# A change to a kernel

A Trainium2 kernel in raw Bass. Each change is traced through the code before it is run; then its result is given, and at the end why.

## The inputs

From the reference program:

~~~python
kernel_name = 'mk_gnn_resnorm_d1_gnn_r8_9a40d8'
~~~

The reference program's inputs, by name, type and shape:

~~~text
x: float32 [6250, 128]
src: int32 [100000]
dst: int32 [100000]
edge_type_6: int32 [100000]
node_type_3: int32 [6250]
L0_gnn_Wk: float32 [5, 3, 128, 128]
L0_gnn_Wq: float32 [5, 3, 128, 128]
L0_gnn_Wv: float32 [5, 3, 128, 128]
L0_gnn_Wa: float32 [5, 3, 128, 128]
L0_gnn_rel_pri: float32 [5, 4, 6]
L0_gnn_rel_att: float32 [5, 4, 6, 32, 32]
L0_gnn_rel_msg: float32 [5, 4, 6, 32, 32]
L0_gnn_skip: float32 [5, 3]
~~~

## The kernel

This version passes the check below. Parts that the changes do not touch are left out, as marked.

~~~python
from contextlib import ExitStack
import concourse.bass as bass
from concourse import mybir
F32 = mybir.dt.float32
BF16 = mybir.dt.bfloat16
I32 = mybir.dt.int32
ALU = mybir.AluOpType
ACT = mybir.ActivationFunctionType
AX = mybir.AxisListType.X
P = 128
N, E, D, H, HD = 6250, 100000, 128, 4, 32
NT, ET, L = 3, 6, 5
TILES = -(-N // P)
LAST = N - (TILES - 1) * P
CHUNKS = -(-E // P)
CB = -(-CHUNKS // P)
STEPS = CHUNKS + TILES - 1
QUADS = -(-STEPS // 4)
SP_ = 4 * QUADS
BS, BQ = 32, 8
BLOCKS = QUADS // BQ
assert BLOCKS * BQ == QUADS and BS * H == P and BS == 4 * BQ
RING = 2 * BQ
LAG = BQ + 4
ITERS = (QUADS - 2 * RING) // RING
assert QUADS == 2 * RING + ITERS * RING
TU = 8
TN = 13
TNS = -(-TILES // TN)
assert TN >= 8
TITERS = (TILES - 1 - 2 * TU) // TU
assert TILES == 2 * TU + TITERS * TU + 1
ROW = 2 * D
AW = D + H
BIG = 1.5e38
NO_DST = 30000.0
EPS = 1e-5
R4 = D // 32
def gnn(nc, x, src, dst, etype, ntype, Wk, Wq, Wv, Wa, pri, att, msg, skip, out):
    table = nc.dram_tensor("table", (TILES * P * ET, ROW), F32, kind="Internal").ap()
    table_tiles = table.rearrange("(t p e) c -> t p (e c)", p=P, e=ET)
    with ExitStack() as ctx:
        def sb(name, shape, dt=F32):
            return ctx.enter_context(nc.sbuf_tensor(name, shape, dt))
        def sem(name):
            return ctx.enter_context(nc.semaphore(name))
        ps = ctx.enter_context(nc.psum_tensor("ps", [P, 8, 512], F32))
        psf = ps[:].rearrange("p b c -> p (b c)")
        ident = sb("ident", [P, P])
# ... lines 50 to 69 left out
        tmask = sb("tmask", [P, TILES, NT])
        alpha = sb("alpha", [P, L, TILES])
# ... lines 72 to 74 left out
        wq = sb("wq", [P, NT, D])
        wv = sb("wv", [P, NT, D])
        wa = sb("wa", [P, NT, D])
        attw = sb("attw", [P, ET, D])
        msgw = sb("msgw", [P, ET, D])
        priw = sb("priw", [P, H, ET])
        h = sb("h", [P, TILES, D])
        qn = sb("qn", [P, TILES, D])
        acc_ = sb("acc", [P, TILES + 1, AW])
        acc = acc_[:, 0:TILES, :]
# ... lines 85 to 105 left out
        off = [0]
        def carve(*shape):
            n = 1
            for v in shape:
                n *= v
            v = flat[:, off[0]:off[0] + n]
            off[0] += n
            assert off[0] <= RING * 4 * ROW
            return v
        tab = carve(2, ET * ROW).rearrange("p (b e c) -> p b e c", b=2, e=ET)
        hm = carve(2, NT * D).rearrange("p (b t c) -> p b t c", b=2, t=NT)
        hmT = carve(2, NT * D).rearrange("p (b t c) -> p b t c", b=2, t=NT)
        kvT = carve(2, 2 * D).rearrange("p (b t c) -> p b t c", b=2, t=2)
        rden = carve(TILES, H).rearrange("p (t c) -> p t c", c=H)
        s_load = sem("graph_loaded")
        s_x = sem("x_loaded")
        s_pool0 = sem("constants_ready")
        s_pre = sem("prepare_dve")
        s_prepe = sem("prepare_pe")
        s_w = sem("weights_loaded")
        s_wa = sem("wa_loaded")
        s_phase = sem("phase_ends")
        s_held = sem("waits_held")
        s_hm = sem("masked_ready")
        s_tr = sem("transposed")
        s_hmT = sem("masked_transposed")
        s_kvq = sem("kvq_done")
        s_kvT = sem("kv_copied")
        s_qn = sem("q_copied")
        s_tabp = sem("table_products")
        s_tabk = sem("table_k_half")
        s_tabv = sem("table_v_half")
        s_tabst = [sem(f"table_stored{i}") for i in range(2)]
        s_hn = sem("normalised")
        s_g = sem("wa_product")
        s_h = sem("h_updated")
        s_gath = [sem(f"gathered{i}") for i in range(RING)]
# ... lines 143 to 157 left out
        def positions(eng, body):
            for k in range(RING):
                body(k, k, 0, k // BQ)
            with eng.Fori(0, ITERS) as it:
                for k in range(RING):
                    body(it * RING + (RING + k), k, it + 1, it * 2 + (2 + k // BQ))
            for q in range(QUADS - RING, QUADS + LAG + 1):
                body(q, q % RING, q // RING, q // BQ)
        def tiles(eng, body):
            for k in range(TU):
                body(k, k % 2, k // 2)
            with eng.Fori(0, TITERS) as it:
                for k in range(TU):
                    body(it * TU + (TU + k), k % 2, it * (TU // 2) + (TU + k) // 2)
            for k in range(TILES - TU - 1, TILES):
                body(k, k % 2, k // 2)
        def stores_before(l, b, pair):
            return (l * (TILES - TILES // 2 if b == 0 else TILES // 2) + pair) * 16
        def at(i, n=1):
            return bass.ds(i, n)
        def tiles_of(q, engine):
# ... lines 179 to 182 left out
        def is_first(v, n=1):
            return isinstance(v, int) and v < n
        def beyond(v, total=QUADS):
            return isinstance(v, int) and v >= total
        def summed(q):
            a = q - LAG
            return None if is_first(a, 0) or beyond(a) else a
        def piece(slot, n):
            k = slot % BQ
            return (None, None) if k > 3 or is_first(n) or beyond(n - 1, BLOCKS) else (k, n - 1)
        def is_last(v, total):
            return isinstance(v, int) and v == total - 1
        def hold(eng, semaphore, value):
            eng.wait_ge(semaphore, value)
            eng.sem_inc(s_held, 1)
        def end_phase(eng, number):
            eng.drain().then_inc(s_phase, 1)
            hold(eng, s_phase, 5 * number)
        PER = 3
        def number(l, k):
            return 2 + l * PER + k
        def layers(eng, edges_, output_, project_, last=None):
            end_phase(eng, 1)
            project_(0, 0)
            end_phase(eng, 2)
            def one(l):
                edges_(l)
                end_phase(eng, number(l, 1))
                output_(l)
                end_phase(eng, number(l, 2))
            with eng.Fori(0, L - 1) as l:
                one(l)
                project_(l + 1, 1)
                end_phase(eng, number(l, 3))
            one(L - 1)
            if last:
                last()
        def tr_base(l, out_):
            return l * (2 * TILES) + (TILES if out_ else 0)
        SM = 4
# ... lines 223 to 229 left out
        def prep_arrays():
            return ((dst_f.rearrange("p (k c) -> p k c", k=CB), 0),
                    (idx_f.rearrange("p (k c) -> p k c", k=CB), 1))
        def prep_sel(kb):
            return flat[:, 1024 + kb * SP_:1024 + (kb + 1) * SP_]
        def prep_dst():
            return step_dst
        block = ctx.enter_context(nc.Block())
        @block.sync
        def _(sp):
# ... lines 240 to 254 left out
            sp.dma_start(nt_raw[:, 0:TILES - 1],
                         ntype[0:(TILES - 1) * P].rearrange("(t p) -> p t", p=P),
                         allow_slow_non_contiguous=True).then_inc(s_load, 16)
            sp.dma_start(nt_raw[0:LAST, TILES - 1:TILES],
                         ntype[(TILES - 1) * P:N].rearrange("(p t) -> p t", t=1)).then_inc(s_load, 16)
            sp.dma_start(alpha[:, :, 0:NT], skip.rearrange("(o l) t -> o l t", o=1).broadcast_to((P, L, NT))
                         ).then_inc(s_load, 16)
            sp.dma_start(h[:, 0:TILES - 1, :], x[0:(TILES - 1) * P, :].rearrange("(t p) c -> p t c", p=P)
                         ).then_inc(s_x, 16)
            sp.dma_start(h[0:LAST, TILES - 1, :], x[(TILES - 1) * P:N, :]).then_inc(s_x, 16)
            sp.wait_ge(s_x, 32)
            def weights(l):
                for w, d in ((wk, Wk), (wq, Wq), (wv, Wv)):
                    for r in range(R4):
                        sp.dma_start(w[32 * r:32 * r + 32, :, :],
                                     d[at(l), :, r:D:R4, :].rearrange("l t i o -> (l i) t o")).then_inc(s_w, 16)
                for w, d in ((attw, att), (msgw, msg)):
                    for hh in range(H):
                        a, b = HD * hh, HD * hh + HD
                        sp.dma_start(w[a:b, :, a:b],
                                     d[at(l), hh, :, :, :].rearrange("l t i o -> (l i) t o")).then_inc(s_w, 16)
                sp.dma_start(priw[:], pri[at(l), :, :].broadcast_to((P, H, ET))).then_inc(s_w, 16)
            WN = 16 * (3 * R4 + 2 * H + 1)
            def wa_load(l):
                for r in range(R4):
                    sp.dma_start(wa[32 * r:32 * r + 32, :, :],
                                 Wa[at(l), :, r:D:R4, :].rearrange("l t i o -> (l i) t o")).then_inc(s_wa, 16)
            def edges_(l):
                wa_load(l)
                hold(sp, s_wa, l * (16 * R4) + 16 * R4)
                if not isinstance(l, int):
                    weights(l + 1)
                    hold(sp, s_w, l * WN + 2 * WN)
            def project_(l, later):
                def body(t, b, pair):
                    hold(sp, s_tabk, l * TILES + t + 1)
                    hold(sp, s_tabv, l * TILES + t + 1)
                    sp.dma_start(table_tiles[at(t), :, :].rearrange("t p c -> (t p) c"),
                                 tab[:, b].rearrange("p e c -> p (e c)")).then_inc(s_tabst[b], 16)
                tiles(sp, body)
                for b in range(2):
                    n = TILES - TILES // 2 if b == 0 else TILES // 2
                    hold(sp, s_tabst[b], l * (n * 16) + n * 16)
            sp.wait_ge(s_pool0, 3)
            weights(0)
            sp.wait_ge(s_w, WN)
            def last():
                xin = flat[:, 0:TILES * D].rearrange("p (t c) -> p t c", t=TILES)
                sp.dma_start(xin[:, 0:TILES - 1, :],
                             x[0:(TILES - 1) * P, :].rearrange("(t p) c -> p t c", p=P)).then_inc(s_x, 16)
                sp.dma_start(xin[0:LAST, TILES - 1, :], x[(TILES - 1) * P:N, :]).then_inc(s_x, 16)
                sp.wait_ge(s_h, L * TILES + 1)
                sp.dma_start(out[0:(TILES - 1) * P, :].rearrange("(t p) c -> p t c", p=P),
                             h[:, 0:TILES - 1, :]).then_inc(s_out, 16)
                sp.dma_start(out[(TILES - 1) * P:N, :], h[0:LAST, TILES - 1, :]).then_inc(s_out, 16)
                sp.wait_ge(s_out, 32)
            layers(sp, edges_, lambda l: None, project_, last)
        @block.gpsimd
        def _(pool):
            pool.memset(raw_dst[:, (CB - 1) * P:CB * P].bitcast(I32),
                        int(NO_DST)).then_inc(s_pool0, 1)
            pool.memset(raw_src[:, (CB - 1) * P:CB * P].bitcast(I32), 0)
            pool.memset(flat[:, (CB - 1) * P:CB * P].bitcast(I32), 0)
            pool.memset(attw[:], 0.0)
            pool.memset(msgw[:], 0.0)
            pool.memset(h[:, TILES - 1, :], 0.0)
            pool.memset(oh[:].rearrange("p a b c -> p (a b c)").bitcast(I32)[:, TILES - 1:TILES], 0)
            pool.drain().then_inc(s_pool0, 2)
# ... lines 323 to 330 left out
            pool.iota(iota_s, [[1, SP_]], base=0,
                      channel_multiplier=0, allow_small_or_imprecise_dtypes=True)
            pool.drain().then_inc(s_pool0, 1)
            def masked(source, t, b):
                pool.tensor_tensor(
                    hm[:, b].rearrange("p t (r i) -> p t r i", r=R4),
                    source.rearrange("p (t i r) -> p t r i", t=1, r=R4).broadcast_to((P, NT, R4, 32)),
                    tmask[:, at(t), :].rearrange("p a (t r i) -> p (a t) r i", r=1, i=1
                                                 ).broadcast_to((P, NT, R4, 32)), ALU.mult)
            def edges_(l):
                def body(q, slot, use, n):
                    if beyond(q):
                        return
                    if not is_first(q, RING):
                        hold(pool, s_wm, l * QUADS + q - (RING - 1))
                    half = slot // BQ
                    if is_first(q):
                        pool.tensor_copy(idx_now[:], idx[:, 0:2 * BS].rearrange("p (a c) -> p a c", a=2))
                        pool.drain()
                    if slot % BQ == 0 and not is_first(q, RING):
                        hold(pool, s_idx, l * (BLOCKS - 2) + n - 1)
                    for j in range(4):
                        c = 4 * (slot % BQ) + j
                        pool.indirect_dma_start(
                            out=rows[:, slot, j, :], out_offset=None, in_=table,
                            in_offset=bass.IndirectOffsetOnAxis(ap=idx_now[:, half, c:c + 1], axis=0)
                        ).then_inc(s_gath[slot], 16)
                positions(pool, body)
            def output_(l):
                def body(t, b, pair):
                    if is_first(t):
                        hold(pool, s_hn, l * TNS + 1)
                    elif not is_first(t, TU) and b == 0:
                        hold(pool, s_hn, l * TNS + TNS)
                    if not is_first(t, 2):
                        hold(pool, s_tr, tr_base(l, 1) + t - 1)
                    masked(acc[:, at(t), 0:D].rearrange("p a c -> p (a c)"), t, b)
                    pool.drain().then_inc(s_hm, 1)
                tiles(pool, body)
            def project_(l, later):
                def body(t, b, pair):
                    if not is_first(t, 2):
                        hold(pool, s_tr, tr_base(l, 0) + t - 1)
                    masked(h[:, at(t), :].rearrange("p a b -> p (a b)"), t, b)
                    pool.drain().then_inc(s_hm, 1)
                tiles(pool, body)
            layers(pool, edges_, output_, project_)
        @block.tensor
        def _(pe):
            cnt = prod[:, 0, 0:TILES]
            pe.wait_ge(s_pre, 1)
            pe.matmul(ps[0:TILES - 1, 0, 0:1], cnt[:, 1:TILES], ones[:, 0:1], start=True,
                      stop=True).then_inc(s_prepe, 1)
            pe.wait_ge(s_pre, 2)
            below = wmsg[:].rearrange("p a b c -> p (a b c)")[0:TILES - 1, 0:SP_]
# ... lines 386 to 409 left out
                if a == 0:
                    pe.matmul(ps[:, 7, 0:BLOCKS], prod[:, 1, P:2 * P], dloc[:, 0:BLOCKS * BS:BS], start=True, stop=True)
                pe.drain().then_inc(s_prepe, 1)
            def turn(l, out_):
                def go(t, b):
                    pe.wait_ge(s_hm, tr_base(l, out_) + t + 1)
                    if not is_first(t, 2):
                        pe.wait_ge(s_hmT, tr_base(l, out_) + t - 1)
                    for t3 in range(NT):
                        last = pe.transpose(ps[:, b, t3 * P:(t3 + 1) * P], hm[:, b, t3, :], ident[:])
                    last.then_inc(s_tr, 1)
                return go
            def project_(l, later):
                go = turn(l, 0)
                def products(t, b):
                    if not is_first(t):
                        pe.wait_ge(s_kvT, l * TILES + t)
                    if not is_first(t, 2):
                        pe.wait_ge(s_tabk, l * TILES + t - 1)
                        pe.wait_ge(s_tabv, l * TILES + t - 1)
                    o = 1 - b
                    for a, w in enumerate((attw, msgw)):
                        for k in range(2):
                            last = pe.matmul(ps[:, 4 + 2 * a + k, 0:3 * D], kvT[:, o, a, :],
                                             w[:, 3 * k:3 * k + 3, :].rearrange("p e c -> p (e c)"),
                                             start=True, stop=True)
                    last.then_inc(s_tabp, 1)
                def body(t, b, pair):
                    if is_first(t):
                        go(0, 0)
                    if not is_last(t, TILES):
                        go(t + 1, 1 - b)
                    pe.wait_ge(s_hmT, tr_base(l, 0) + t + 1)
                    if not is_first(t, 2):
                        pe.wait_ge(s_kvT, l * TILES + t - 1)
                        pe.wait_ge(s_qn, l * TILES + t - 1)
                    for a, w in enumerate((wk, wv)):
                        for t3 in range(NT):
                            pe.matmul(ps[:, 2 + b, a * P:(a + 1) * P], w[:, t3, :], hmT[:, b, t3, :],
                                      start=(t3 == 0), stop=(t3 == NT - 1))
                    for t3 in range(NT):
                        last = pe.matmul(ps[:, 2 + b, 2 * P:3 * P], hmT[:, b, t3, :], wq[:, t3, :],
                                         start=(t3 == 0), stop=(t3 == NT - 1))
                    last.then_inc(s_kvq, 1)
                    if not is_first(t):
                        products(t, b)
                    if is_last(t, TILES):
                        products(t + 1, 1 - b)
                tiles(pe, body)
            def output_(l):
                go = turn(l, 1)
                def body(t, b, pair):
                    if is_first(t):
                        go(0, 0)
                    if not is_last(t, TILES):
                        go(t + 1, 1 - b)
                    pe.wait_ge(s_hmT, tr_base(l, 1) + t + 1)
                    if not is_first(t, 2):
                        pe.wait_ge(s_h, l * TILES + t - 1)
                    for t3 in range(NT):
                        last = pe.matmul(ps[:, 2 + b, 0:D], hmT[:, b, t3, :], wa[:, t3, :],
                                         start=(t3 == 0), stop=(t3 == NT - 1))
                    last.then_inc(s_g, 1)
                tiles(pe, body)
            def edges_(l):
                def turn_onehot(q, b, pair):
                    pe.wait_ge(s_oh[b], l * (QUADS // 2) + pair + 1)
                    if not is_first(q):
                        pe.wait_ge(s_ohT, l * QUADS + q)
                    pb = ps[:, 0, :].bitcast(BF16)
                    for j in range(4):
                        last = pe.transpose(pb[:, j * P:(j + 1) * P], oh[:, b, j, :], identb[:])
                    last.then_inc(s_ohp, 1)
                def softmax_piece(k, n, par):
                    g = l * (SM * BLOCKS) + SM * n
                    if k == 0:
                        if not is_first(n):
                            hold(pe, s_smd, g)
                        hold(pe, s_dot, l * QUADS + BQ * n + BQ)
                        pe.transpose(ps[:, 1, 0:P], score[:, par, :], ident[:]).then_inc(s_smp, 1)
                    if k == 1:
                        hold(pe, s_smd, g + 1)
                        pe.matmul(ps[0:H, 1, 0:2 * BS], same_head[:], ends[:].rearrange("p e s -> p (e s)"),
                                  start=True, stop=True).then_inc(s_smp, 1)
                    if k == 2:
                        hold(pe, s_smd, g + 2)
                        pe.matmul(ps[:, 1, 2 * BS:4 * BS], same_headT[:], carry[:].rearrange("p e s -> p (e s)"),
                                  start=True, stop=True).then_inc(s_smp, 1)
                    if k == 3:
                        hold(pe, s_sme, l * BLOCKS + n + 1)
                        pe.transpose(ps[:, 1, P:2 * P], aT[:], ident[:])
                        pe.matmul(ps[:, 1, 2 * P:2 * P + H], ones[0:H, :], fade4[:, 1, :],
                                  start=True, stop=True).then_inc(s_smp, 1)
                def body(q, slot, use, n):
                    b = slot % 2
                    if is_first(q):
                        turn_onehot(0, 0, 0)
                    if not beyond(q + 1):
                        turn_onehot(q + 1, 1 - b, use * (RING // 2) + (slot + 1) // 2)
                    if not beyond(q):
                        ts = tiles_of(q, mybir.EngineType.PE)
                        pe.wait_ge(s_ohT, l * QUADS + q + 1)
                        if not is_first(q, 2):
                            pe.wait_ge(s_dot, l * QUADS + q - 1)
                        for j in range(4):
                            last = pe.matmul(ps[:, 2 + b, j * P:(j + 1) * P], ohT[:, b, j, :],
                                             qn[:, at(ts[j]), :].rearrange("p a c -> p (a c)"),
                                             start=True, stop=True)
                        last.then_inc(s_qe, 1)
                    a = summed(q)
                    if a is not None:
                        ta = tiles_of(a, mybir.EngineType.PE)
                        pe.wait_ge(s_ohf, l * QUADS + a + 1)
                        pe.wait_ge(s_wm, l * QUADS + a + 1)
                        if not is_first(a, 2):
                            pe.wait_ge(s_add, l * QUADS + a - 1)
                        for i in range(2):
                            bank = ps[:, 4 + 2 * b + i, :]
                            pe.matmul(bank[:, AW:2 * AW], identb[:], zeros[:], start=True, stop=True)
                            pe.matmul(bank[:, 0:AW], ohf[:, b, 2 * i, :], wmsg[:, b, 2 * i, :],
                                      start=False, stop=True, skip_group_check=True)
                            on = nc.s_assert_within(
                                ta[2 * i + 1] - ta[2 * i], 0, 1,
                                skip_runtime_bounds_check_because="a step moves on by one tile at most")
                            last = pe.matmul(bank[:, at(on * AW, AW)],
                                             ohf[:, b, 2 * i + 1, :], wmsg[:, b, 2 * i + 1, :],
                                             start=False, stop=True, skip_group_check=True)
                        last.then_inc(s_agg, 1)
                    k, m = piece(slot, n)
                    if k is not None:
                        softmax_piece(k, m, 1 - slot // BQ)
                positions(pe, body)
            layers(pe, edges_, output_, project_)
        @block.scalar
        def _(act):
            def copied(l, out_):
                def body(t, b, pair):
                    act.wait_ge(s_tr, tr_base(l, out_) + t + 1)
                    if not is_first(t, 2):
                        act.wait_ge(s_g if out_ else s_kvq, l * TILES + t - 1)
                    act.copy(hmT[:, b].rearrange("p a c -> p (a c)"), ps[:, b, 0:NT * P]).then_inc(s_hmT, 1)
                return body
            def project_(l, later):
                turned = copied(l, 0)
                def v_half(t, b, pair):
                    act.wait_ge(s_tabp, l * TILES + t + 1)
                    if not is_first(t, 2):
                        act.wait_ge(s_tabst[b], stores_before(l, b, pair))
                    act.copy(tab[:, b, :, D:ROW].rearrange("p (k e) c -> p k e c", k=2),
                             ps[:, 6:8, 0:3 * D].rearrange("p k (e c) -> p k e c", e=3)).then_inc(s_tabv, 1)
                def body(t, b, pair):
                    if is_first(t):
                        turned(0, 0, 0)
                    if not is_last(t, TILES):
                        turned(t + 1, 1 - b, None)
                    act.wait_ge(s_kvq, l * TILES + t + 1)
                    if not is_first(t, 2):
                        act.wait_ge(s_tabp, l * TILES + t - 1)
                    act.copy(kvT[:, b].rearrange("p a c -> p (a c)"), ps[:, 2 + b, 0:2 * P]).then_inc(s_kvT, 1)
                    if not is_first(t):
                        v_half(t - 1, 1 - b, pair - 1 + b)
                    if is_last(t, TILES):
                        v_half(t, b, pair)
                tiles(act, body)
            def edges_(l):
                squares = prod[:, 1, :].bitcast(BF16).rearrange("p (u c) -> p u c", u=2)
                def onehot(out_, q, b, turn, used=None):
                    if isinstance(q, int):
                        act.drain()
                    for j in range(4):
                        act.activation(squares[:, turn % 2, j * P:(j + 1) * P], iota_n[:], ACT.Square,
                                       bias=dloc[:, at(4 * q + j)], scale=-1.0)
                    act.drain()
                    if used is not None:
                        act.wait_ge(s_agg, used)
                    return act.activation(out_[:, b].rearrange("p s c -> p (s c)"), squares[:, turn % 2, :],
                                          ACT.Relu, bias=ones[:, 0:1], scale=-1.0)
                def body(q, slot, use, n):
                    b = slot % 2
                    turn = 3 * (slot // 2)
                    if is_first(q):
                        onehot(oh, 0, 0, 1).then_inc(s_oh[0], 1)
                    if not beyond(q):
                        act.wait_ge(s_ohp, l * QUADS + q + 1)
                        if not is_first(q, 2):
                            act.wait_ge(s_qe, l * QUADS + q - 1)
                        act.copy(ohT[:, b].rearrange("p s c -> p (s c)"),
                                 ps[:, 0, :].bitcast(BF16)[:, 0:4 * P]).then_inc(s_ohT, 1)
                    k, m = piece(slot, n)
                    if k == 3:
                        act.wait_ge(s_smd, l * (SM * BLOCKS) + SM * m + 3)
                        act.activation(fade4[:, 1, :], fade4[:, 0, :], ACT.Exp)
                        act.activation(aT[:], aT[:], ACT.Exp).then_inc(s_sme, 1)
                    if b == 0 and not beyond(q + 2):
                        onehot(oh, q + 2, b, turn).then_inc(s_oh[b], 1)
                    a = summed(q + 1)
                    if a is not None:
                        onehot(ohf, a, 1 - b, turn + 1 + b, None if is_first(a, 2) else l * QUADS + a - 1).then_inc(s_ohf, 1)
                positions(act, body)
            act.wait_ge(s_load, 16 * 12)
            act.activation(beta[:, :, 0:NT], alpha[:, :, 0:NT], ACT.Exp, scale=-1.0).then_inc(s_act, 1)
            def last():
                act.wait_ge(s_smd, L * SM * BLOCKS + 1)
                act.activation(prod[:, 0, 0:TILES], prod[:, 1, 0:TILES], ACT.Sqrt).then_inc(s_act, 1)
            layers(act, edges_, lambda l: tiles(act, copied(l, 1)), project_, last)
        @block.vector
        def _(dve):
            f2 = "p a b c -> p (a b c)"
# ... lines 618 to 652 left out
            def two(v):
                return v.rearrange("p (k c) -> p k c", k=2)
# ... lines 655 to 667 left out
            def repeated(v):
                return v[:, 0:4 * QUADS].rearrange("p (s h) -> p s h", h=1).broadcast_to((P, 4 * QUADS, H))
# ... lines 670 to 676 left out
            def to_cap(o, v):
                return dve.tensor_scalar(o, v, 2 * BIG, -BIG, ALU.mult, ALU.add)
# ... lines 679 to 694 left out
            def by_block(v):
                return v[:, 0:4 * QUADS].rearrange("p (n s) -> p n s", s=BS)
            dve.tensor_tensor(join_fwd[:, :, 1:BS + 1], by_block(one), by_block(join), ALU.min)
            dve.tensor_tensor(join_bwd[:], one, join[:, 1:SP_ + 1], ALU.min)
            NB = BLOCKS * P
# ... lines 700 to 741 left out
            dve.tensor_scalar(beta[:], alpha[:], -1.0, 1.0, ALU.mult, ALU.add)
            def project_(l, later):
                dve.tensor_scalar(priw[:], priw[:], float(HD) ** -0.5, None, ALU.mult)
                dve.drain()
                def k_half(t, b, pair):
                    dve.wait_ge(s_tabp, l * TILES + t + 1)
                    if not is_first(t, 2):
                        dve.wait_ge(s_tabst[b], stores_before(l, b, pair))
                    for k in range(2):
                        last = dve.tensor_tensor(
                            tab[:, b, 3 * k:3 * k + 3, 0:D].rearrange("p e (h c) -> p e h c", h=H),
                            ps[:, 4 + k, 0:3 * D].rearrange("p (e h c) -> p e h c", e=3, h=H),
                            priw[:, :, 3 * k:3 * k + 3].rearrange("p h (e c) -> p e h c", c=1
                                                                 ).broadcast_to((P, 3, H, HD)), ALU.mult)
                    last.then_inc(s_tabk, 1)
                def body(t, b, pair):
                    dve.wait_ge(s_kvq, l * TILES + t + 1)
                    dve.wait_ge(s_kvT, l * TILES + t + 1)
                    dve.tensor_copy(qn[:, at(t), :].rearrange("p a c -> p (a c)"),
                                    ps[:, 2 + b, 2 * P:3 * P]).then_inc(s_qn, 1)
                    if not is_first(t):
                        k_half(t - 1, 1 - b, pair - 1 + b)
                    if is_last(t, TILES):
                        k_half(t, b, pair)
                tiles(dve, body)
            def output_(l):
                dve.tensor_scalar(rden, acc[:, :, D:AW], 0.5, None, ALU.max)
                dve.drain()
                dve.reciprocal(rden, rden)
                dve.drain()
                for a in range(0, TILES, TN):
                    z = min(a + TN, TILES)
                    rows_ = acc[:, a:z, 0:D].rearrange("p t (h c) -> p t h c", h=H)
                    dve.tensor_tensor(rows_, rows_,
                                      rden[:, a:z, :].rearrange("p t (h c) -> p t h c", c=1
                                                                ).broadcast_to((P, z - a, H, HD)),
                                      ALU.mult).then_inc(s_hn, 1)
                dve.tensor_tensor(h[:], h[:], beta[:, at(l), :].rearrange("p a (t c) -> p (a t) c", c=1
                                                                          ).broadcast_to((P, TILES, D)), ALU.mult)
                dve.drain()
                def body(t, b, pair):
                    hrow = h[:, at(t), :].rearrange("p a c -> p (a c)")
                    dve.wait_ge(s_g, l * TILES + t + 1)
                    dve.scalar_tensor_tensor(out=hrow, in0=ps[:, 2 + b, 0:D],
                                             scalar=alpha[:, at(l), at(t)].rearrange("p a b -> p (a b)"),
                                             in1=hrow, op0=ALU.mult, op1=ALU.add).then_inc(s_h, 1)
                tiles(dve, body)
            def edges_(l):
                def onehot(q, b):
                    for j in range(4):
                        last = dve.tensor_scalar(oh[:, b, j, :], iota_nb[:], dloc[:, at(4 * q + j)], None,
                                                 ALU.is_equal)
                    return last
# ... lines 795 to 849 left out
                def body(q, slot, use, n):
# ... lines 851 to 867 left out
                    if slot % BQ == 2 and not is_first(n) and not beyond(n + 1, BLOCKS):
                        dve.tensor_copy(idx_now[:, 1 - slot // BQ, :], idx[:, at((n + 1) * BS, BS)]).then_inc(s_idx, 1)
                    if b == 1 and not beyond(q + 2):
                        dve.wait_ge(s_ohp, l * QUADS + q + 1)
# ... lines 872 to 937 left out
_INS = ['x', 'src', 'dst', 'edge_type_6', 'node_type_3', 'L0_gnn_Wk', 'L0_gnn_Wq', 'L0_gnn_Wv', 'L0_gnn_Wa',
        'L0_gnn_rel_pri', 'L0_gnn_rel_att', 'L0_gnn_rel_msg', 'L0_gnn_skip']
def kernel(**inputs):
# ... lines 941 to 946 left out
    for name in _INS:
        a = _np.ascontiguousarray(inputs[name])
        arrays[f"in_{name}"] = a
        args.append(nc.dram_tensor(f"in_{name}", a.shape, _mybir.dt.from_np(a.dtype), kind="ExternalInput").ap())
    args.append(nc.dram_tensor("out_0", (N, D), _mybir.dt.float32, kind="ExternalOutput").ap())
# ... lines 952 to 955 left out
~~~

## The check

Each version is built for the chip and then run in the instruction-level simulator with its race detector on. The run must end, and the outputs must be finite and agree with the reference within bounds. A version can fail by a data race, a semaphore race, a deadlock, NaN or inf, wrong values, a read of memory that it has not written, or a refusal by the build. The simulator fills memory that was never written with NaN and refuses most reads of bytes that still belong to an earlier tile.

## Change 1, to the kernel above

~~~diff
--- before.py
+++ after.py
@@ -25,9 +25,6 @@
 ITERS = (QUADS - 2 * RING) // RING
 assert QUADS == 2 * RING + ITERS * RING
 TU = 8
-TN = 13
-TNS = -(-TILES // TN)
-assert TN >= 8
 TITERS = (TILES - 1 - 2 * TU) // TU
 assert TILES == 2 * TU + TITERS * TU + 1
 ROW = 2 * D
@@ -75,8 +72,8 @@
         wq = sb("wq", [P, NT, D])
         wv = sb("wv", [P, NT, D])
         wa = sb("wa", [P, NT, D])
-        attw = sb("attw", [P, ET, D])
-        msgw = sb("msgw", [P, ET, D])
+        attw = sb("attw", [P, ET, HD])
+        msgw = sb("msgw", [P, ET, HD])
         priw = sb("priw", [P, H, ET])
         h = sb("h", [P, TILES, D])
         qn = sb("qn", [P, TILES, D])
@@ -113,10 +110,13 @@
             assert off[0] <= RING * 4 * ROW
             return v
         tab = carve(2, ET * ROW).rearrange("p (b e c) -> p b e c", b=2, e=ET)
-        hm = carve(2, NT * D).rearrange("p (b t c) -> p b t c", b=2, t=NT)
         hmT = carve(2, NT * D).rearrange("p (b t c) -> p b t c", b=2, t=NT)
         kvT = carve(2, 2 * D).rearrange("p (b t c) -> p b t c", b=2, t=2)
+        staged = carve(2, D).rearrange("p (b c) -> p b c", b=2)
+        aggT = carve(2, D).rearrange("p (b c) -> p b c", b=2)
         rden = carve(TILES, H).rearrange("p (t c) -> p t c", c=H)
+        share = carve(TILES, NT).rearrange("p (t c) -> p t c", c=NT)
+        type_row = carve(TILES, P)
         s_load = sem("graph_loaded")
         s_x = sem("x_loaded")
         s_pool0 = sem("constants_ready")
@@ -126,17 +126,20 @@
         s_wa = sem("wa_loaded")
         s_phase = sem("phase_ends")
         s_held = sem("waits_held")
-        s_hm = sem("masked_ready")
+        s_types = sem("types_loaded")
+        s_hm = sem("staged_ready")
         s_tr = sem("transposed")
         s_hmT = sem("masked_transposed")
         s_kvq = sem("kvq_done")
         s_kvT = sem("kv_copied")
         s_qn = sem("q_copied")
         s_tabp = sem("table_products")
+        s_tabk1 = sem("table_k_heads_01")
+        s_tabv1 = sem("table_v_heads_23")
         s_tabk = sem("table_k_half")
         s_tabv = sem("table_v_half")
         s_tabst = [sem(f"table_stored{i}") for i in range(2)]
-        s_hn = sem("normalised")
+        s_hn = sem("denominators_ready")
         s_g = sem("wa_product")
         s_h = sem("h_updated")
         s_gath = [sem(f"gathered{i}") for i in range(RING)]
@@ -268,10 +271,10 @@
                     for r in range(R4):
                         sp.dma_start(w[32 * r:32 * r + 32, :, :],
                                      d[at(l), :, r:D:R4, :].rearrange("l t i o -> (l i) t o")).then_inc(s_w, 16)
-                for w, d in ((attw, att), (msgw, msg)):
-                    for hh in range(H):
-                        a, b = HD * hh, HD * hh + HD
-                        sp.dma_start(w[a:b, :, a:b],
+                for hh in range(H):
+                    a, b = HD * hh, HD * hh + HD
+                    for w, d in ((attw, att), (msgw, msg)):
+                        sp.dma_start(w[a:b, :, :],
                                      d[at(l), hh, :, :, :].rearrange("l t i o -> (l i) t o")).then_inc(s_w, 16)
                 sp.dma_start(priw[:], pri[at(l), :, :].broadcast_to((P, H, ET))).then_inc(s_w, 16)
             WN = 16 * (3 * R4 + 2 * H + 1)
@@ -279,13 +282,26 @@
                 for r in range(R4):
                     sp.dma_start(wa[32 * r:32 * r + 32, :, :],
                                  Wa[at(l), :, r:D:R4, :].rearrange("l t i o -> (l i) t o")).then_inc(s_wa, 16)
+            def types_load():
+                whole = (TILES - 1) * P
+                sp.dma_start(type_row[:, 0:whole].bitcast(I32),
+                             ntype[0:whole].rearrange("(o n) -> o n", o=1).broadcast_to((P, whole))
+                             ).then_inc(s_types, 16)
+                sp.dma_start(type_row[:, whole:N].bitcast(I32),
+                             ntype[whole:N].rearrange("(o n) -> o n", o=1).broadcast_to((P, LAST))
+                             ).then_inc(s_types, 16)
             def edges_(l):
                 wa_load(l)
                 hold(sp, s_wa, l * (16 * R4) + 16 * R4)
                 if not isinstance(l, int):
                     weights(l + 1)
                     hold(sp, s_w, l * WN + 2 * WN)
+            def output_(l):
+                if not isinstance(l, int):
+                    types_load()
             def project_(l, later):
+                if not later:
+                    types_load()
                 def body(t, b, pair):
                     hold(sp, s_tabk, l * TILES + t + 1)
                     hold(sp, s_tabv, l * TILES + t + 1)
@@ -308,15 +324,13 @@
                              h[:, 0:TILES - 1, :]).then_inc(s_out, 16)
                 sp.dma_start(out[(TILES - 1) * P:N, :], h[0:LAST, TILES - 1, :]).then_inc(s_out, 16)
                 sp.wait_ge(s_out, 32)
-            layers(sp, edges_, lambda l: None, project_, last)
+            layers(sp, edges_, output_, project_, last)
         @block.gpsimd
         def _(pool):
             pool.memset(raw_dst[:, (CB - 1) * P:CB * P].bitcast(I32),
                         int(NO_DST)).then_inc(s_pool0, 1)
             pool.memset(raw_src[:, (CB - 1) * P:CB * P].bitcast(I32), 0)
             pool.memset(flat[:, (CB - 1) * P:CB * P].bitcast(I32), 0)
-            pool.memset(attw[:], 0.0)
-            pool.memset(msgw[:], 0.0)
             pool.memset(h[:, TILES - 1, :], 0.0)
             pool.memset(oh[:].rearrange("p a b c -> p (a b c)").bitcast(I32)[:, TILES - 1:TILES], 0)
             pool.drain().then_inc(s_pool0, 2)
@@ -331,12 +345,6 @@
             pool.iota(iota_s, [[1, SP_]], base=0,
                       channel_multiplier=0, allow_small_or_imprecise_dtypes=True)
             pool.drain().then_inc(s_pool0, 1)
-            def masked(source, t, b):
-                pool.tensor_tensor(
-                    hm[:, b].rearrange("p t (r i) -> p t r i", r=R4),
-                    source.rearrange("p (t i r) -> p t r i", t=1, r=R4).broadcast_to((P, NT, R4, 32)),
-                    tmask[:, at(t), :].rearrange("p a (t r i) -> p (a t) r i", r=1, i=1
-                                                 ).broadcast_to((P, NT, R4, 32)), ALU.mult)
             def edges_(l):
                 def body(q, slot, use, n):
                     if beyond(q):
@@ -357,21 +365,22 @@
                         ).then_inc(s_gath[slot], 16)
                 positions(pool, body)
             def output_(l):
+                hold(pool, s_hn, l + 1)
                 def body(t, b, pair):
-                    if is_first(t):
-                        hold(pool, s_hn, l * TNS + 1)
-                    elif not is_first(t, TU) and b == 0:
-                        hold(pool, s_hn, l * TNS + TNS)
                     if not is_first(t, 2):
                         hold(pool, s_tr, tr_base(l, 1) + t - 1)
-                    masked(acc[:, at(t), 0:D].rearrange("p a c -> p (a c)"), t, b)
+                    pool.tensor_tensor(staged[:, b, :].rearrange("p (r h c) -> p h c r", r=R4, h=H),
+                                       acc[:, at(t), 0:D].rearrange("p a (h c r) -> p (a h) c r", h=H, r=R4),
+                                       rden[:, at(t), :].rearrange("p a (h c r) -> p (a h) c r", c=1, r=1
+                                                                   ).broadcast_to((P, H, HD // R4, R4)), ALU.mult)
                     pool.drain().then_inc(s_hm, 1)
                 tiles(pool, body)
             def project_(l, later):
                 def body(t, b, pair):
                     if not is_first(t, 2):
                         hold(pool, s_tr, tr_base(l, 0) + t - 1)
-                    masked(h[:, at(t), :].rearrange("p a b -> p (a b)"), t, b)
+                    pool.tensor_copy(staged[:, b, :].rearrange("p (r i) -> p r i", r=R4),
+                                     h[:, at(t), :].rearrange("p a (i r) -> p r (a i)", r=R4))
                     pool.drain().then_inc(s_hm, 1)
                 tiles(pool, body)
             layers(pool, edges_, output_, project_)
@@ -410,28 +419,23 @@
                 if a == 0:
                     pe.matmul(ps[:, 7, 0:BLOCKS], prod[:, 1, P:2 * P], dloc[:, 0:BLOCKS * BS:BS], start=True, stop=True)
                 pe.drain().then_inc(s_prepe, 1)
-            def turn(l, out_):
+            def project_(l, later):
                 def go(t, b):
-                    pe.wait_ge(s_hm, tr_base(l, out_) + t + 1)
-                    if not is_first(t, 2):
-                        pe.wait_ge(s_hmT, tr_base(l, out_) + t - 1)
-                    for t3 in range(NT):
-                        last = pe.transpose(ps[:, b, t3 * P:(t3 + 1) * P], hm[:, b, t3, :], ident[:])
-                    last.then_inc(s_tr, 1)
-                return go
-            def project_(l, later):
-                go = turn(l, 0)
+                    if not is_first(t, 2):
+                        pe.wait_ge(s_hmT, tr_base(l, 0) + t - 1)
+                    pe.wait_ge(s_hm, tr_base(l, 0) + t + 1)
+                    pe.transpose(ps[:, b, 0:P], staged[:, b, :], ident[:]).then_inc(s_tr, 1)
                 def products(t, b):
-                    if not is_first(t):
-                        pe.wait_ge(s_kvT, l * TILES + t)
+                    o = 1 - b
+                    pe.wait_ge(s_kvT, l * TILES + t)
                     if not is_first(t, 2):
                         pe.wait_ge(s_tabk, l * TILES + t - 1)
                         pe.wait_ge(s_tabv, l * TILES + t - 1)
-                    o = 1 - b
                     for a, w in enumerate((attw, msgw)):
-                        for k in range(2):
-                            last = pe.matmul(ps[:, 4 + 2 * a + k, 0:3 * D], kvT[:, o, a, :],
-                                             w[:, 3 * k:3 * k + 3, :].rearrange("p e c -> p (e c)"),
+                        for hh in range(H):
+                            last = pe.matmul(ps[:, 4 + hh, a * ET * HD:(a + 1) * ET * HD],
+                                             kvT[HD * hh:HD * hh + HD, o, a, :],
+                                             w[HD * hh:HD * hh + HD, :, :].rearrange("p e c -> p (e c)"),
                                              start=True, stop=True)
                     last.then_inc(s_tabp, 1)
                 def body(t, b, pair):
@@ -457,7 +461,11 @@
                         products(t + 1, 1 - b)
                 tiles(pe, body)
             def output_(l):
-                go = turn(l, 1)
+                def go(t, b):
+                    if not is_first(t, 2):
+                        pe.wait_ge(s_hmT, tr_base(l, 1) + t - 1)
+                    pe.wait_ge(s_hm, tr_base(l, 1) + t + 1)
+                    pe.transpose(ps[:, b, 0:P], staged[:, b, :], ident[:]).then_inc(s_tr, 1)
                 def body(t, b, pair):
                     if is_first(t):
                         go(0, 0)
@@ -466,10 +474,8 @@
                     pe.wait_ge(s_hmT, tr_base(l, 1) + t + 1)
                     if not is_first(t, 2):
                         pe.wait_ge(s_h, l * TILES + t - 1)
-                    for t3 in range(NT):
-                        last = pe.matmul(ps[:, 2 + b, 0:D], hmT[:, b, t3, :], wa[:, t3, :],
-                                         start=(t3 == 0), stop=(t3 == NT - 1))
-                    last.then_inc(s_g, 1)
+                    pe.matmul(ps[:, 2 + b, 0:NT * D], aggT[:, b, :], wa[:].rearrange("p t c -> p (t c)"),
+                              start=True, stop=True).then_inc(s_g, 1)
                 tiles(pe, body)
             def edges_(l):
                 def turn_onehot(q, b, pair):
@@ -542,34 +548,35 @@
             layers(pe, edges_, output_, project_)
         @block.scalar
         def _(act):
-            def copied(l, out_):
-                def body(t, b, pair):
-                    act.wait_ge(s_tr, tr_base(l, out_) + t + 1)
-                    if not is_first(t, 2):
-                        act.wait_ge(s_g if out_ else s_kvq, l * TILES + t - 1)
-                    act.copy(hmT[:, b].rearrange("p a c -> p (a c)"), ps[:, b, 0:NT * P]).then_inc(s_hmT, 1)
-                return body
             def project_(l, later):
-                turned = copied(l, 0)
                 def v_half(t, b, pair):
                     act.wait_ge(s_tabp, l * TILES + t + 1)
                     if not is_first(t, 2):
                         act.wait_ge(s_tabst[b], stores_before(l, b, pair))
-                    act.copy(tab[:, b, :, D:ROW].rearrange("p (k e) c -> p k e c", k=2),
-                             ps[:, 6:8, 0:3 * D].rearrange("p k (e c) -> p k e c", e=3)).then_inc(s_tabv, 1)
+                    def heads(a):
+                        return act.copy(tab[:, b, :, D + a * HD:D + (a + 2) * HD].rearrange("p e (h c) -> p h e c", h=2),
+                                        ps[:, 4 + a:6 + a, ET * HD:2 * ET * HD].rearrange("p h (e c) -> p h e c", e=ET))
+                    heads(2).then_inc(s_tabv1, 1)
+                    act.wait_ge(s_tabk1, l * TILES + t + 1)
+                    heads(0).then_inc(s_tabv, 1)
                 def body(t, b, pair):
-                    if is_first(t):
-                        turned(0, 0, 0)
-                    if not is_last(t, TILES):
-                        turned(t + 1, 1 - b, None)
                     act.wait_ge(s_kvq, l * TILES + t + 1)
                     if not is_first(t, 2):
                         act.wait_ge(s_tabp, l * TILES + t - 1)
                     act.copy(kvT[:, b].rearrange("p a c -> p (a c)"), ps[:, 2 + b, 0:2 * P]).then_inc(s_kvT, 1)
+                    act.copy(qn[:, at(t), :].rearrange("p a c -> p (a c)"),
+                             ps[:, 2 + b, 2 * P:3 * P]).then_inc(s_qn, 1)
                     if not is_first(t):
                         v_half(t - 1, 1 - b, pair - 1 + b)
                     if is_last(t, TILES):
                         v_half(t, b, pair)
+                tiles(act, body)
+            def output_(l):
+                def body(t, b, pair):
+                    act.wait_ge(s_tr, tr_base(l, 1) + t + 1)
+                    if not is_first(t, 2):
+                        act.wait_ge(s_g, l * TILES + t - 1)
+                    act.copy(aggT[:, b, :], ps[:, b, 0:P]).then_inc(s_hmT, 1)
                 tiles(act, body)
             def edges_(l):
                 squares = prod[:, 1, :].bitcast(BF16).rearrange("p (u c) -> p u c", u=2)
@@ -611,7 +618,7 @@
             def last():
                 act.wait_ge(s_smd, L * SM * BLOCKS + 1)
                 act.activation(prod[:, 0, 0:TILES], prod[:, 1, 0:TILES], ACT.Sqrt).then_inc(s_act, 1)
-            layers(act, edges_, lambda l: tiles(act, copied(l, 1)), project_, last)
+            layers(act, edges_, output_, project_, last)
         @block.vector
         def _(dve):
             f2 = "p a b c -> p (a b c)"
@@ -742,23 +749,36 @@
             dve.tensor_scalar(beta[:], alpha[:], -1.0, 1.0, ALU.mult, ALU.add)
             def project_(l, later):
                 dve.tensor_scalar(priw[:], priw[:], float(HD) ** -0.5, None, ALU.mult)
-                dve.drain()
+                dve.memset(type_row[:, N:TILES * P].bitcast(I32), 0)
+                dve.drain()
+                hold(dve, s_types, l * 32 + 32)
+                def masked(t, b):
+                    dve.wait_ge(s_tr, tr_base(l, 0) + t + 1)
+                    if not is_first(t, 2):
+                        dve.wait_ge(s_kvq, l * TILES + t - 1)
+                    types = type_row[:, at(t * P, P)].bitcast(I32)
+                    for t3 in range(NT):
+                        last = dve.scalar_tensor_tensor(out=hmT[:, b, t3, :], in0=types, scalar=float(t3),
+                                                        in1=ps[:, b, 0:P], op0=ALU.is_equal, op1=ALU.mult)
+                    last.then_inc(s_hmT, 1)
                 def k_half(t, b, pair):
                     dve.wait_ge(s_tabp, l * TILES + t + 1)
                     if not is_first(t, 2):
                         dve.wait_ge(s_tabst[b], stores_before(l, b, pair))
-                    for k in range(2):
-                        last = dve.tensor_tensor(
-                            tab[:, b, 3 * k:3 * k + 3, 0:D].rearrange("p e (h c) -> p e h c", h=H),
-                            ps[:, 4 + k, 0:3 * D].rearrange("p (e h c) -> p e h c", e=3, h=H),
-                            priw[:, :, 3 * k:3 * k + 3].rearrange("p h (e c) -> p e h c", c=1
-                                                                 ).broadcast_to((P, 3, H, HD)), ALU.mult)
-                    last.then_inc(s_tabk, 1)
+                    def heads(a):
+                        return dve.tensor_tensor(
+                            tab[:, b, :, a * HD:(a + 2) * HD].rearrange("p e (h c) -> p h e c", h=2),
+                            ps[:, 4 + a:6 + a, 0:ET * HD].rearrange("p h (e c) -> p h e c", e=ET),
+                            priw[:, a:a + 2, :].rearrange("p h (e c) -> p h e c", c=1
+                                                          ).broadcast_to((P, 2, ET, HD)), ALU.mult)
+                    heads(0).then_inc(s_tabk1, 1)
+                    dve.wait_ge(s_tabv1, l * TILES + t + 1)
+                    heads(2).then_inc(s_tabk, 1)
                 def body(t, b, pair):
-                    dve.wait_ge(s_kvq, l * TILES + t + 1)
-                    dve.wait_ge(s_kvT, l * TILES + t + 1)
-                    dve.tensor_copy(qn[:, at(t), :].rearrange("p a c -> p (a c)"),
-                                    ps[:, 2 + b, 2 * P:3 * P]).then_inc(s_qn, 1)
+                    if is_first(t):
+                        masked(0, 0)
+                    if not is_last(t, TILES):
+                        masked(t + 1, 1 - b)
                     if not is_first(t):
                         k_half(t - 1, 1 - b, pair - 1 + b)
                     if is_last(t, TILES):
@@ -766,25 +786,25 @@
                 tiles(dve, body)
             def output_(l):
                 dve.tensor_scalar(rden, acc[:, :, D:AW], 0.5, None, ALU.max)
+                dve.tensor_tensor(share, tmask[:], alpha[:, at(l), :].rearrange("p a (t c) -> p (a t) c", c=1
+                                                                                ).broadcast_to((P, TILES, NT)),
+                                  ALU.mult)
                 dve.drain()
                 dve.reciprocal(rden, rden)
-                dve.drain()
-                for a in range(0, TILES, TN):
-                    z = min(a + TN, TILES)
-                    rows_ = acc[:, a:z, 0:D].rearrange("p t (h c) -> p t h c", h=H)
-                    dve.tensor_tensor(rows_, rows_,
-                                      rden[:, a:z, :].rearrange("p t (h c) -> p t h c", c=1
-                                                                ).broadcast_to((P, z - a, H, HD)),
-                                      ALU.mult).then_inc(s_hn, 1)
+                dve.drain().then_inc(s_hn, 1)
                 dve.tensor_tensor(h[:], h[:], beta[:, at(l), :].rearrange("p a (t c) -> p (a t) c", c=1
                                                                           ).broadcast_to((P, TILES, D)), ALU.mult)
                 dve.drain()
                 def body(t, b, pair):
                     hrow = h[:, at(t), :].rearrange("p a c -> p (a c)")
                     dve.wait_ge(s_g, l * TILES + t + 1)
-                    dve.scalar_tensor_tensor(out=hrow, in0=ps[:, 2 + b, 0:D],
-                                             scalar=alpha[:, at(l), at(t)].rearrange("p a b -> p (a b)"),
-                                             in1=hrow, op0=ALU.mult, op1=ALU.add).then_inc(s_h, 1)
+                    for t3 in range(NT):
+                        last = dve.scalar_tensor_tensor(out=hrow, in0=ps[:, 2 + b, t3 * D:(t3 + 1) * D],
+                                                        scalar=share[:, at(t), t3:t3 + 1].rearrange("p a b -> p (a b)"),
+                                                        in1=hrow, op0=ALU.mult, op1=ALU.add)
+                        if t3 < NT - 1:
+                            dve.drain()
+                    last.then_inc(s_h, 1)
                 tiles(dve, body)
             def edges_(l):
                 def onehot(q, b):
~~~

### Trace

1. The diff, in order.
- Constants: `TN`, `TNS` and an assert go.
- `attw`, `msgw` shrink from [P, 6, 128] to [P, 6, 32].
- Carves: `hm` goes; `staged`, `aggT`, `share`, `type_row` arrive in `flat`.
- Semaphores: `s_types`, `s_tabk1`, `s_tabv1` are new; `s_hn` changes meaning.
- sync: weight DMAs fill [32, 6, 32] pieces; `types_load` runs in `project_(0,0)` and looped `output_`.
- gpsimd: two memsets go; `masked` becomes a scaled, permuted write (output) or copy (project) into `staged`.
- tensor: one transpose per tile into bank b; products are 32-row matmuls into banks 4..7; output is one 384-column matmul.
- scalar: takes over `qn`, splits the V copy in two, writes `aggT`.
- vector: masks during evacuation into `hmT`, splits the K half, builds `share`, adds three terms to `h`.

2. Space. TILES = 49. Words: tab 3072, hmT 768, kvT 512, staged 256, aggT 256, rden 196, share 147, type_row 6272, total 11479. The assert allows 16·4·256 = 16384. The named tensors shrink, so SBUF does not grow.

3. Does the larger carve cover live bytes? `type_row` lies at words 5207..11478. Gathers over all 16 slots start at once in `edges_`, and `end_phase(eng, 1)` separates preparation from `project_(0,0)`. In `output_`, `types_load` touches only `type_row`, disjoint from rden, share, staged and aggT. Lines 85 to 105 are left out, so other aliases are not visible.

4. Count of `s_types`. `project_(0,0)` adds 32, and the vector engine waits for 0·32+32. `output_(l)` in the loop adds 32 more, and `project_(l + 1, 1)` waits for (l+1)·32+32: 64, then 96, up to 160 for layer 4. `output_(4)` has an int l and issues nothing. The next pair is issued only after phase barriers, so both DMAs of every pair are complete when the full count arrives. No partial count can meet a wait.

5. Is every type word written? The DMAs cover 0..6143 and 6144..6249. `dve.memset(type_row[:, N:TILES * P]...)` covers 6250..6271, followed by a drain. The last masked slice starts at 48·128 = 6144 and ends at 6272, the exact width. Padding nodes get type 0, and their `h` rows were zeroed by `pool.memset(h[:, TILES - 1, :], 0.0)`.

6. Weights without memsets. The four hh writes `w[a:b, :, :]` cover partitions 0..127 and the whole 192 words, so no stale word is read. The count is 12 + 8 + 1 = 21 DMAs, which matches `WN`. `attw[32hh+i, e, o]` is att[hh, e, i, o], which is the old diagonal block.

7. Products. Stationary `kvT[HD*hh:HD*hh+HD, o, a, :]` and moving `w[HD*hh...]` share start partitions 0/32/64/96. The output is 128 partitions × 192 columns: 0..191 for K, 192..383 for V, in bank 4+hh. Do different row tiles meet in one bank? The Trainium skill's PSUM page names that as a collision. Here bank 4+hh gets only row tile hh, in both a trips. The second `start=True` clears bits but not data, and the K group is already closed. The tensor engine page states that matmuls complete in program order, so `last.then_inc(s_tabp, 1)` covers all eight.

8. Reading banks 4..7 from two engines. Vector `heads(0)` reads 4,5 and scalar `heads(2)` reads 6,7. Scalar then waits on `s_tabk1` ≥ t+1 before 4,5; vector waits on `s_tabv1` ≥ t+1 before 6,7. Each first half increments before the crossing wait, so no cycle and no shared bank. PE `products(t)` waits for `s_tabk` and `s_tabv` ≥ t−1, meaning tile t−2 is fully evacuated. Both engines wait on `s_tabst[b]` before their first write, and the store waits for both final increments. K columns 0..127 and V columns 128..255 are disjoint.

9. Project pipeline at t = 0: pool fills staged 0 and 1; PE `go(0,0)`, `go(1,1)`; vector `masked(0,0)`, then `masked(1,1)`; PE kvq(0) needs `s_hmT` ≥ 1. At t = 10, PE `go(11)` needs hmT ≥ 10, from vector body 8. kvq(10) needs hmT ≥ 11, from vector body 9 where `masked(10)` precedes `k_half(8)`. `products(10)` needs tabk ≥ 9, from `k_half(8)` in that body; it needs tabp ≥ 9 (PE body 9) and tabv1 ≥ 9 (scalar body 9, after copying kvT(9)). All sources lie earlier. At t = 48 no `go` runs, and `products(49, 1)` needs kvT ≥ 49, which scalar supplies before its last `v_half`. The chain ends.

10. Buffer reuse in project. `hmT[b]` for tile t waits for kvq ≥ t−1, the readers of tile t−2. Bank b is rewritten after hmT ≥ t−1. Bank 2+b waits for `s_kvT` and `s_qn` ≥ t−1. `kvT[b]` waits for tabp ≥ t−1, and `staged[b]` for `s_tr` ≥ t−1. The removed vector wait on `s_kvT` guarded a bank which vector no longer reads in this phase.

11. Two engines now increment `s_hmT`: vector in project, scalar in output, 49 each. Every engine's drain and five-way `s_phase` hold lie between them, so base values l·98 and l·98+49 each have a single source.

12. Permutations. Project puts channel 4i+r at 32r+i, matching `d[..., r:D:R4, :]`. Output puts channel 32h+4c+r at 32r+8h+c; i = 8h+c gives 4i+r, the same place. `rden` broadcasts to (P, 4, 8, 4), and no pattern exceeds three free dimensions. Both gpsimd operations stay in SBUF.

13. Operand legality. The mask operation reads int32 from SBUF and fp32 from PSUM, one PSUM tensor, with comparison scalars 0, 1 and 2; the Vector page converts integers to fp32, exact here. The builder's attitude to mixed input dtypes in this instruction is not printed. The output matmul has 384 fp32 columns, inside a bank.

14. Output. `share` and the maximum precede a drain; the reciprocal is drained with `then_inc(s_hn, 1)`, and pool waits for l+1. `share[t, t3]` is type mask × alpha, so summing three products equals the old masked sum times alpha. Drains separate the read-modify-writes of `hrow`; the last carries `s_h`. `aggT[b]` waits for `s_g` ≥ t−1, and bank 2+b for `s_h` ≥ t−1. At t = 0 the h scaling is already drained.

15. Unseen parts: add_window, body, edges_, kernel, last, maxima, softmax_piece and tiles_of are partly left out. Printed uses of `hm`, `turn`, `TN` and `TNS` are all removed.

16. Weighing. No printed line gives a fault. The riskiest new access is the crossed evacuation of banks 4..7, closed by `act.wait_ge(s_tabk1, l * TILES + t + 1)` and its vector twin. The residual risk is a build refusal over the int32/PSUM mask operand or a hidden alias of `flat`. The forecast is a pass.

Verdict before the run: it passes the check (chance of passing: 85 in 100).

### Result

The version passed the check. It also gave the right result on a Trainium2 chip.

## Why change 1 passed

A near version failed with a data race:

~~~text
PsumBankConflict: PSUM bank conflict (core 0): DVE READ(ps) and the earlier PE WRITE(ps) both use PSUM bank 4, partitions 0-31, and nothing orders them: the earlier instruction is PE instruction #114 and engine DVE is only synchronized with PE instructions through #113.
Prior Instruction I-3320 :  PE Matmult out=[dt.float32@ps_set+2240:[[4096, 128], [1, 192]]] in=[dt.float32@msgw_set:[[192, 32], [1, 192]], dt.float32@rows_set+3968:[[16384, 32], [1, 128]]] start_tensor_calc=True stop_tensor_calc=True tile_size=(32, 128) tile_position=(0, 0) 
[cut]
~~~

From that version to this one (the hunks that bear on the fault; 7 others are left out):

~~~diff
--- before.py
+++ after.py
@@ -134,6 +134,7 @@
         s_kvT = sem("kv_copied")
         s_qn = sem("q_copied")
-        s_tabkp = sem("table_k_products")
-        s_tabvp = sem("table_v_products")
+        s_tabp = sem("table_products")
+        s_tabk1 = sem("table_k_heads_01")
+        s_tabv1 = sem("table_v_heads_23")
         s_tabk = sem("table_k_half")
         s_tabv = sem("table_v_half")
@@ -423,7 +429,8 @@
                     o = 1 - b
                     pe.wait_ge(s_kvT, l * TILES + t)
-                    for a, (w, taken, made) in enumerate(((attw, s_tabk, s_tabkp), (msgw, s_tabv, s_tabvp))):
-                        if not is_first(t, 2):
-                            pe.wait_ge(taken, l * TILES + t - 1)
+                    if not is_first(t, 2):
+                        pe.wait_ge(s_tabk, l * TILES + t - 1)
+                        pe.wait_ge(s_tabv, l * TILES + t - 1)
+                    for a, w in enumerate((attw, msgw)):
                         for hh in range(H):
                             last = pe.matmul(ps[:, 4 + hh, a * ET * HD:(a + 1) * ET * HD],
@@ -431,5 +438,5 @@
                                              w[HD * hh:HD * hh + HD, :, :].rearrange("p e c -> p (e c)"),
                                              start=True, stop=True)
-                        last.then_inc(made, 1)
+                    last.then_inc(s_tabp, 1)
                 def body(t, b, pair):
                     if is_first(t):
@@ -544,14 +551,17 @@
             def project_(l, later):
                 def v_half(t, b, pair):
-                    act.wait_ge(s_tabvp, l * TILES + t + 1)
+                    act.wait_ge(s_tabp, l * TILES + t + 1)
                     if not is_first(t, 2):
                         act.wait_ge(s_tabst[b], stores_before(l, b, pair))
-                    act.copy(tab[:, b, :, D:ROW].rearrange("p e (h c) -> p h e c", h=H),
-                             ps[:, 4:8, ET * HD:2 * ET * HD].rearrange("p h (e c) -> p h e c", e=ET)
-                             ).then_inc(s_tabv, 1)
+                    def heads(a):
+                        return act.copy(tab[:, b, :, D + a * HD:D + (a + 2) * HD].rearrange("p e (h c) -> p h e c", h=2),
+                                        ps[:, 4 + a:6 + a, ET * HD:2 * ET * HD].rearrange("p h (e c) -> p h e c", e=ET))
+                    heads(2).then_inc(s_tabv1, 1)
+                    act.wait_ge(s_tabk1, l * TILES + t + 1)
+                    heads(0).then_inc(s_tabv, 1)
                 def body(t, b, pair):
                     act.wait_ge(s_kvq, l * TILES + t + 1)
                     if not is_first(t, 2):
-                        act.wait_ge(s_tabvp, l * TILES + t - 1)
+                        act.wait_ge(s_tabp, l * TILES + t - 1)
                     act.copy(kvT[:, b].rearrange("p a c -> p (a c)"), ps[:, 2 + b, 0:2 * P]).then_inc(s_kvT, 1)
                     act.copy(qn[:, at(t), :].rearrange("p a c -> p (a c)"),
@@ -756,10 +763,16 @@
                     last.then_inc(s_hmT, 1)
                 def k_half(t, b, pair):
-                    dve.wait_ge(s_tabkp, l * TILES + t + 1)
+                    dve.wait_ge(s_tabp, l * TILES + t + 1)
                     if not is_first(t, 2):
                         dve.wait_ge(s_tabst[b], stores_before(l, b, pair))
-                    dve.tensor_copy(tab[:, b, :, 0:D].rearrange("p e (h c) -> p h e c", h=H),
-                                    ps[:, 4:8, 0:ET * HD].rearrange("p h (e c) -> p h e c", e=ET)
-                                    ).then_inc(s_tabk, 1)
+                    def heads(a):
+                        return dve.tensor_tensor(
+                            tab[:, b, :, a * HD:(a + 2) * HD].rearrange("p e (h c) -> p h e c", h=2),
+                            ps[:, 4 + a:6 + a, 0:ET * HD].rearrange("p h (e c) -> p h e c", e=ET),
+                            priw[:, a:a + 2, :].rearrange("p h (e c) -> p h e c", c=1
+                                                          ).broadcast_to((P, 2, ET, HD)), ALU.mult)
+                    heads(0).then_inc(s_tabk1, 1)
+                    dve.wait_ge(s_tabv1, l * TILES + t + 1)
+                    heads(2).then_inc(s_tabk, 1)
                 def body(t, b, pair):
                     if is_first(t):
~~~

The riskiest place is banks 4 to 7. Bank `4 + hh` now holds head hh's K product in columns 0 to 191 and its V product in 192 to 383, so the K and V readers need the same banks.

Two orderings keep this right. First, `last.then_inc(s_tabp, 1)` follows all eight matmuls, and both readers wait for it; the Trainium skill's tensor engine page says matmuls complete in program order. Second, DVE reads banks 4 and 5 while ACT reads 6 and 7. They swap only after `act.wait_ge(s_tabk1, ...)` and `dve.wait_ge(s_tabv1, ...)`. PE refills after both `s_tabk` and `s_tabv`.

The near version incremented `s_tabkp` after the four K products, and DVE waited only for that. The message shows PE #114 reading `msgw` and writing `ps_set+2240`, which is 4·512 + 192: the V product of head 0, in bank 4. DVE was synchronized only through #113, by the code the last K product. Disjoint columns do not help: the skill's PSUM page makes the unit bank × quadrant, and the message names bank 4, partitions 0-31.

The near version's readers also each spanned `ps[:, 4:8, ...]` with nothing between ACT and DVE; the message does not report that pair.

The trace in hindsight. Step 8 decided it, with step 7: one `s_tabp` increment covers all eight products, then the two readers keep to different bank pairs until the crossed waits. Step 9 shows that those waits close no cycle. The build and pass settle step 13's doubt about the int32 and PSUM operands of the mask instruction. Step 3's doubt about hidden aliases of `flat` rested on left-out lines; the check reported no race there, and the chip result was right.

To carry over. When a PSUM re-layout puts two products with different readers into the same banks, check that each reader waits for every matmul writing those banks and that the two readers are ordered per bank, even where their columns are disjoint.
